# A change to a kernel

A Trainium2 kernel in raw Bass. Each change is traced through the code before it is run; then its result is given, and at the end why.

## The inputs

From the reference program:

~~~python
kernel_name = 'mk_decoder_preln_d2_seqx_r8_6fa470'
~~~

The reference program's inputs, by name, type and shape:

~~~text
x: float32 [16, 64, 128]
ctx_768: float32 [16, 64, 96]
mask_BxS2_bk0: bool [16, 64]
L0_attn_qkv_kernel: float32 [128, 384]
L0_attn_qkv_bias: float32 [1, 384]
L0_xattn_Wq: float32 [128, 128]
L0_xattn_bq: float32 [128]
L0_xattn_Wk: float32 [96, 128]
L0_xattn_bk: float32 [128]
L0_xattn_Wv: float32 [96, 128]
L0_xattn_bv: float32 [128]
L0_ffn_gate_w: float32 [8, 128]
L0_ffn_w1: float32 [8, 128, 128]
L0_ffn_b1: float32 [8, 128]
L0_ffn_w2: float32 [8, 128, 128]
L0_ffn_b2: float32 [8, 128]
L0_ffn_w3: float32 [8, 128, 128]
L0_ffn_b3: float32 [8, 128]
L0_ffn_sw1: float32 [128, 128]
L0_ffn_sb1: float32 [128]
L0_ffn_sw2: float32 [128, 128]
L0_ffn_sb2: float32 [128]
L0_ffn_sw3: float32 [128, 128]
L0_ffn_sb3: float32 [128]
L1_attn_A: float32 [32, 32]
L1_attn_B: float32 [32, 128]
L1_attn_C: float32 [128, 32]
L1_attn_gamma: float32 [128]
L1_attn_beta: float32 [128]
L1_xattn_W_q: float32 [128, 512]
L1_xattn_W_k: float32 [96, 512]
L1_xattn_W_v: float32 [96, 512]
L1_xattn_W_o: float32 [512, 128]
L1_xattn_b_o: float32 [128]
L1_ffn_Wg: float32 [128, 8]
L1_ffn_W1: float32 [8, 128, 256]
L1_ffn_W2: float32 [8, 256, 128]
~~~

## The kernel

This version passes the check below. Parts that the changes do not touch are left out, as marked.

~~~python
import concourse.bass as bass
from concourse import mybir
from contextlib import ExitStack
def decoder_kernel(nc: bass.Bass, w, out):
    fp32 = mybir.dt.float32
    bf16 = mybir.dt.bfloat16
    int32 = mybir.dt.int32
    uint8 = mybir.dt.uint8
    ALU = mybir.AluOpType
    ACT = mybir.ActivationFunctionType
    AX = mybir.AxisListType
    B, S, D = w["x"].shape
    DC = w["ctx_768"].shape[2]
    P = 128
    NT = B * S // P
    N = B * S
    HALF = N // 2
    EPS = 1e-5
    CH, HD = 16, 8
# ... lines 20 to 27 stand in the diff
    XATTN1_SCALE = DH1 ** -0.5
    NHP = H1 // 2
    E0 = 8
# ... lines 31 to 33 left out
    NS = 32
    BQ = P // NS
    ROUNDS = 6
# ... lines 37 to 39 left out
    HT = NT // 2
    HB = B // 2
    ctx = ExitStack()
    with ctx:
        def sb(name, shape, dt=fp32):
            return ctx.enter_context(nc.sbuf_tensor(name, shape, dt))
        def sem(name):
            return ctx.enter_context(nc.semaphore(name))
# ... lines 48 to 51 left out
        bank = [ctx.enter_context(nc.psum_tensor(f"bank{i}", [P, 512], fp32)) for i in range(8)]
        X = sb("X", [P, NT, D])
        XN = sb("XN", [P, NT, D])
        XT = sb("XT", [P, N])
# ... lines 56 to 59 left out
        CTXT = sb("CTXT", [DC, N])
        ident = sb("ident", [P, P])
        perm = sb("perm", [P, P], bf16)
        causal = sb("causal", [P, NPAIR, S], bf16)
        onesb = sb("onesb", [P, P], bf16)
        trib = sb("trib", [P, P], bf16)
# ... lines 66 to 69 left out
        cols = sb("cols", [P, 31])
        Wp = sb("Wp", [P, 3, D])
# ... lines 72 to 74 left out
        bv0 = sb("bv0", [P, D])
# ... lines 76 to 79 left out
        Bn = sb("Bn", [NS, D])
        Cn = sb("Cn", [P, BQ, NS])
        BT = sb("BT", [P, NS])
        CT = sb("CT", [P, BQ, D])
        Apow = sb("Apow", [P, ROUNDS, 2, P])
# ... lines 85 to 91 left out
        Wqkv = Wo1[:, 0:3, :].rearrange("p a d -> p (a d)")
        Wg = sb("Wg", [P, E1])
# ... lines 94 to 120 stand in the diff
        rO = sb("rO", [P, B, NPAIR])
        K0T = sb("K0T", [P, N])
# ... lines 123 to 144 left out
        add = sb("add", [P, E1], int32)
        eqb = sb("eqb", [P, NT, E1], bf16)
        ST = sb("ST", [P, 2, 2, S])
# ... lines 148 to 155 stand in the diff
        ld_x = pair_of("ld_x")
        ld_ctx = sem("ld_ctx")
        ld_vecs = sem("ld_vecs")
        ld_qkv = sem("ld_qkv")
        ld_x0 = sem("ld_x0")
        ld_bv = sem("ld_bv")
        ld_mask = sem("ld_mask")
        ld_ssm = sem("ld_ssm")
# ... lines 164 to 168 left out
        c_ident = sem("c_ident")
# ... lines 170 to 175 stand in the diff
        xn_ready = pair_of("xn_ready")
        xt_psum = pair_of("xt_psum")
        xt_ready = pair_of("xt_ready")
        prep_psum = sem("prep_psum")
        prep_act = sem("prep_act")
        v0_psum = sem("v0_psum")
        v0_ready = sem("v0_ready")
        mask_ready = sem("mask_ready")
        kv_psum = sem("kv_psum")
# ... lines 185 to 202 stand in the diff
        a_scores = sem("a_scores")
# ... lines 204 to 208 left out
        a_norm = sem("a_norm")
        o_psum = pair_of("o_psum")
        o_act = pair_of("o_act")
        o_dve = pair_of("o_dve")
# ... lines 213 to 235 left out
        f_h = sem("f_h")
# ... lines 237 to 242 left out
        s_gelu = pair_of("s_gelu")
# ... lines 244 to 271 left out
        def half(h):
            return slice(h * HALF, (h + 1) * HALF)
# ... lines 274 to 280 stand in the diff
            def tokens(ap):
                return ap.rearrange("b s d -> (b s) d").rearrange("(t p) d -> p t d", p=P)
            for h in range(2):
                sp.dma_start(X[:, tiles(h), :], tokens(w["x"])[:, tiles(h), :]).then_inc(ld_x[h], 16)
            sp.dma_start(Wqkv[:, :], w["L0_attn_qkv_kernel"]).then_inc(ld_qkv, 16)
            sp.dma_start(vecs[0:3, :].rearrange("s (c e) -> s c e", e=HD),
                         w["L0_attn_qkv_bias"].rearrange("o (c s e) -> (o s) c e", s=3, e=HD)).then_inc(ld_vecs, 16)
            for row, name in ((3, "L0_xattn_bq"), (4, "L0_xattn_bk"), (13, "L0_ffn_sb1"), (22, "L0_ffn_sb3")):
                sp.dma_start(vecs[row:row + 1, :], w[name].unsqueeze(0)).then_inc(ld_vecs, 16)
            for row, name in ((5, "L0_ffn_b1"), (14, "L0_ffn_b3"), (23, "L0_ffn_gate_w")):
                sp.dma_start(vecs[row:row + 8, :], w[name]).then_inc(ld_vecs, 16)
            sp.dma_start(CTX[:, :, :], tokens(w["ctx_768"])).then_inc(ld_ctx, 16)
# ... lines 293 to 320 stand in the diff
                sp.dma_start(o_d[h, :, :].rearrange("(c e) (b s) -> e b c s", e=HD, s=S)
                             .rearrange("e b c s -> (e b) c s"), OT2).then_inc(st_o[h], 16)
# ... lines 323 to 331 stand in the diff
                                     ).then_inc(ld_f1, 16)
            for t in range(NT):
                sp.wait_ge(m_done, t + 1)
                sp.dma_start(out.rearrange("b s d -> (b s) d")[t * P:(t + 1) * P, :], X[:, t, :]
                             ).then_inc(st_out, 16)
            sp.wait_ge(st_out, 16 * NT)
        @block.gpsimd
        def _(pool):
            nc.gpsimd.memset(ident[:, :], 0.0).then_inc(c_zero, 1)
            nc.gpsimd.memset(magic[:, :], 0x5f3759df).then_inc(c_magic, 1)
            pool.wait_ge(c_zero, 1)
# ... lines 343 to 362 stand in the diff
            nc.gpsimd.tensor_copy(perm[:, :].rearrange("k (g c t) -> k g c t", g=2, c=CH),
                                  ident[:, :].rearrange("k (g t c) -> k g c t", g=2, c=CH)).then_inc(c_misc, 1)
            for e in range(E0):
# ... lines 366 to 372 stand in the diff
                nc.gpsimd.affine_select(out=part, in_=part, compare_op=ALU.is_ge, fill=-1.0e38, base=0,
                                        pattern=[[0, NPAIR], [-1, S]], channel_multiplier=1).then_inc(c_misc, 1)
            pool.wait_ge(c_misc, 4 + E0 + 2)
            nc.gpsimd.affine_select(out=trib[:, :], in_=trib[:, :], compare_op=ALU.is_gt, fill=0.0, base=0,
                                    pattern=[[1, P]], channel_multiplier=-1).then_inc(c_misc, 1)
# ... lines 378 to 386 stand in the diff
                pool.dma_start(dst[:, E0, :], w[one]).then_inc(ld_f0, 16)
# ... lines 388 to 393 left out
            for dst, name in ((gamma, "L1_attn_gamma"), (beta, "L1_attn_beta"), (bo, "L1_xattn_b_o")):
                pool.dma_start(dst[:, :], w[name].partition_broadcast(P)).then_inc(ld_rows, 16)
# ... lines 396 to 407 left out
            for t in range(NT):
                if t % HT == 0:
                    h = t // HT
                    pool.wait_ge(xn_ready[h], 5 * HT)
                    rows = X[:, h * HT:(h + 1) * HT, :]
# ... lines 413 to 416 left out
        C_MISC = 4 + E0 + 2 + 1 + 2
        @block.tensor
        def _(pe):
            mm = nc.tensor.matmul
# ... lines 421 to 429 left out
            pe.wait_ge(c_ident, 1)
            pe.wait_ge(ld_vecs, 128)
            nc.tensor.transpose(bank[4][:, 0:31], vecs[:, :], ident[0:31, 0:31]).then_inc(prep_psum, 1)
            pe.wait_ge(c_wp, 1)
            pe.wait_ge(prep_act, 1)
# ... lines 435 to 446 stand in the diff
                for t in range(HT):
# ... lines 448 to 454 stand in the diff
            pe.wait_ge(ld_x0, 48)
# ... lines 456 to 480 stand in the diff
                    pe.wait_ge(pow_ready, 1)
                if n >= 3:
# ... lines 483 to 497 stand in the diff
                    last = nc.tensor.transpose(bank[3 + n % 2][:, p4 * P:(p4 + 1) * P],
                                               Es[:, n % 3, p4 * P:(p4 + 1) * P], ident[:, :])
                last.then_inc(a_tr, 1)
# ... lines 501 to 508 stand in the diff
                    first = (4 * n + p4) * 2 * VW
                    last = mm(bank[5][:, p4 * VN:(p4 + 1) * VN],
                              PTs[:, n % 2, p4 * P:(p4 + 1) * P], att[:, first:first + VN], start=True, stop=True)
                last.then_inc(a_pv, 1)
# ... lines 513 to 520 stand in the diff
                    if pair % 4 == 3:
# ... lines 522 to 529 stand in the diff
                if h == 0:
                    pe.wait_ge(o_act[0], 1)
# ... lines 532 to 554 left out
            def cross0_values(h):
                pe.wait_ge(b_trc[h], 1)
                pe.wait_ge(v0_ready, 2)
                for i in range(HB):
                    u, o, r, t = i // 4, (i // 2) % 2, i % 2, i // 2
                    first = h * HALF + 2 * P + u * P + o * S
# ... lines 561 to 576 left out
            def up0_first(h, e):
# ... lines 578 to 584 stand in the diff
                    pe.wait_ge(f_silu, i - 1)
                mm(bank[i % 2][:, :], W1a[:, e, :], XT[:, half(h)], start=True, stop=True).then_inc(f_h1, 1)
            def up0_third(h, e):
                i = (E0 + 1) * h + e
                if i >= 2:
                    pe.wait_ge(f_h, i - 1)
                mm(bank[2 + i % 2][:, :], W3a[:, e, :], XT[:, half(h)], start=True, stop=True).then_inc(f_h3, 1)
# ... lines 592 to 594 left out
            def down0(h, e):
# ... lines 596 to 602 left out
                for t in range(HT):
                    dst = bank[4 + i % 2][:, t * P:(t + 1) * P]
                    tt = h * HT + t
                    last = mm(dst, hid0[:, i % 2, t * P:(t + 1) * P], W2a[:, e, :], start=True, stop=not shared)
                    if shared:
                        last = mm(dst, combT[:, tt * P:(tt + 1) * P], b2a[:, :], start=False, stop=True)
                last.then_inc(f_out, 1)
# ... lines 610 to 624 stand in the diff
                    tile = HT * h + i
                    last = mm(bank[kv_bank(j)][:, :], CTXT[:, tile * P:(tile + 1) * P], Wv1[:, :], start=True, stop=True)
                last.then_inc(kv_psum, 1)
            def inject(h):
                pe.wait_ge(xt_ready[h], 4)
                for q in range(BQ):
                    first = h * HALF + q * 2 * S
# ... lines 632 to 634 left out
            def widen(h, r):
                k = 2 ** r
                pe.wait_ge(s_state[h], r + 1)
                dst = bank[7][:, 0:2 * S].rearrange("p (b s) -> p b s", s=S)[:, :, k:S]
                mm(dst, Apow[:, r, 1, :], ST[:, h, :, 0:S - k], start=False, stop=(r == ROUNDS - 1),
                   skip_group_check=True).then_inc(s_psum[h], 1)
# ... lines 641 to 646 left out
            def queries1(h, i):
# ... lines 648 to 652 left out
                mm(bank[4 + 2 * h + i % 2][:, :], Wq1[:, i * P:(i + 1) * P], XT[:, half(h)], start=True, stop=True
                   ).then_inc(c_q[h], 1)
# ... lines 655 to 661 stand in the diff
                bias = per_col(maskrow[0:1, t * P:(t + 1) * P], NHP)
                mm(dst[:, :], onesb[0:1, :], bias, start=True, stop=False, skip_group_check=True)
# ... lines 664 to 740 left out
            def prefix():
# ... lines 742 to 744 left out
                for t in range(NT - 1):
                    last = mm(bank[7][:, (t + 1) * E1:NT * E1], onesb[:, :], per_col(eqb[:, t, :], NT - 1 - t),
                              start=False, stop=(t == NT - 2), skip_group_check=True)
                last.then_inc(r_pre, 1)
# ... lines 749 to 773 stand in the diff
            gate(0)
# ... lines 775 to 794 left out
            for e in range(E0 + 1):
# ... lines 796 to 816 left out
                    widen(0, 3)
# ... lines 818 to 831 stand in the diff
                queries1(0, i)
# ... lines 833 to 843 stand in the diff
                    transpose_probs1(t - 1)
# ... lines 845 to 851 stand in the diff
# ... lines 852 to 873 left out
        def _(act):
            AF = nc.scalar.activation
# ... lines 876 to 899 stand in the diff
            act.wait_ge(prep_psum, 4)
            act.wait_ge(c_fill, 4)
            AF(BT[:, :], bank[2][:, 0:NS], ACT.Copy)
            for q in range(BQ):
                rows = slice(q * NS, (q + 1) * NS)
                AF(CT[rows, q, :], bank[2][rows, NS:NS + P], ACT.Copy)
            AF(Apow[:, 0, 1, :], bank[2][:, NS + P:NS + 2 * P], ACT.Copy).then_inc(pow_ready, 1)
# ... lines 907 to 921 stand in the diff
                AF(Es[:, n % 3, :], Es[:, n % 3, :], ACT.Exp, scale=ATTN_SCALE).then_inc(a_exp, 1)
            def copy_probs(n):
# ... lines 924 to 926 left out
                AF(PTs[:, n % 2, :], bank[3 + n % 2][:, :], ACT.Copy).then_inc(a_trc, 1)
# ... lines 928 to 958 left out
            def weigh0(h, e):
# ... lines 960 to 964 left out
                for t in range(HT):
                    tt = HT * h + t
                    last = AF(part0[:, i % 2, t, :], bank[4 + i % 2][:, t * P:(t + 1) * P], ACT.Copy,
                              scale=comb[:, tt, e:e + 1])
                last.then_inc(f_part, 1)
            def keys_values1(j):
                h, i = j // 8, (j % 8) // 2
                act.wait_ge(kv_psum, j + 1)
                dst = K1T[:, i, half(h)] if j % 2 == 0 else V1[:, HT * h + i, :]
                AF(dst, bank[kv_bank(j)][:, :], ACT.Copy).then_inc(kv_ready, 1)
# ... lines 975 to 996 left out
            def gelu(e, f, h):
# ... lines 998 to 1001 left out
                AF(hid[:, e % 2, f, half(h)], bank[i % 4][:, :], ACT.Gelu).then_inc(m_gelu, 1)
            def copy_ys(e, h):
                act.wait_ge(m_down, 2 * e + h + 1)
                AF(ys[:, e, tiles(h), :], bank[4 + h][:, :].rearrange("p (t d) -> p t d", d=D), ACT.Copy
                   ).then_inc(m_ys, 1)
# ... lines 1007 to 1026 stand in the diff
            for e in range(1, E0 + 1):
# ... lines 1028 to 1042 left out
            for e in range(E0 + 1):
# ... lines 1044 to 1048 left out
                weigh0((0, 1)[e > 0], (e - 1) % (E0 + 1))
# ... lines 1050 to 1072 stand in the diff
                    copy_probs1(t - 1)
# ... lines 1074 to 1095 left out
        def _(dve):
            V = nc.vector
            steps = [0]
            def then(ins):
                steps[0] += 1
                ins.then_inc(v_step, 1)
                dve.wait_ge(v_step, steps[0])
# ... lines 1103 to 1158 left out
            dve.wait_ge(c_magic, 1)
# ... lines 1160 to 1195 stand in the diff
                o = o.rearrange("p q (r v) -> p q r v", r=2)
                then(V.reciprocal(rO[:, n, :].rearrange("p (q r) -> p q r", r=2), o[:, :, :, 2 * HD]))
                inv = rO[:, n, :].rearrange("p (q r) -> p q r", r=2)
                for g2 in range(2):
                    rows = slice(g2 * S, (g2 + 1) * S)
# ... lines 1201 to 1213 left out
            def outputs_by_feature(h):
# ... lines 1215 to 1221 left out
                last.then_inc(o_dve[h], 1)
            def add_attention(h):
# ... lines 1224 to 1238 stand in the diff
                e = E0s[:, h * HALF:h * HALF + 2 * P].rearrange("p (a s) -> p a s", s=S)
                then(V.tensor_reduce(sm[:, NT + h, 0, 0:4], s, AX.X, ALU.max))
                V.tensor_tensor(e, s, per_row(sm[:, NT + h, 0, 0:4], S), ALU.subtract).then_inc(b_sub[h], 1)
            def cross0_prob(h):
# ... lines 1243 to 1246 left out
                V.tensor_tensor(e, e, per_row(sm[:, NT + h, 2, 0:4], S), ALU.mult).then_inc(b_prob[h], 1)
# ... lines 1248 to 1394 left out
            for n in range(B + 4):
                if n >= 4:
# ... lines 1397 to 1417 stand in the diff
            ln_moments(1, 1)
# ... lines 1419 to 1549 left out
~~~

## The check

Each version is built for the chip and then run in the instruction-level simulator with its race detector on. The run must end, and the outputs must be finite and agree with the reference within bounds. A version can fail by a data race, a semaphore race, a deadlock, NaN or inf, wrong values, a read of memory that it has not written, or a refusal by the build. The simulator fills memory that was never written with NaN and refuses most reads of bytes that still belong to an earlier tile. The race detector takes semaphore waits and drains, with what follows from them, as order. Queue order serves between TensorE's matmuls and transposes, except in the row-tile case below; on another engine it does not order a compute instruction's write after an earlier compute instruction's read, whatever the distance. It also counts as data races, when nothing orders them, two engines on one PSUM bank and 32-partition quadrant, reads included; two matmuls from different row tiles of one tiling mode into one bank and quadrant; and two Pool instructions in which different Q7 cores both read or both write the same 16 partitions, the cores being counted from each operand's start partition. A wait on an engine's compute instruction covers its earlier compute instructions. Most reads of SBUF or PSUM bytes last written under another tensor's name are refused, padding included.

## Change 1, to the kernel above

~~~diff
--- before.py
+++ after.py
@@ -20,8 +20,7 @@
     GT = S // CH
     NPAIR = S // (2 * GT)
     VW = 2 * HD + 1
-    VN = 6 * VW
-    TERMS = 9
+    VN = 2 * VW
     ATTN_SCALE = 1.0 / (2.0 * D) ** 0.5
     XATTN0_SCALE = 1.0 / float(D) ** 0.5
     H1, DH1 = 8, 64
@@ -94,27 +93,31 @@
         Wb = sb("Wb", [P, 2 * E1 * F1 * P])
         W1b = Wb[:, 0:E1 * F1 * P].rearrange("p (e f) -> p e f", e=E1)
         W2b = Wb[:, E1 * F1 * P:].rearrange("p (e k d) -> p e k d", e=E1, d=D)
-        QS = Wb[:, 0:3 * N].bitcast(bf16).rearrange("p (s a n) -> p s a n", s=2, a=3)
+        KH = Wb[:, 0:N].rearrange("p (c n t) -> p n c t", c=CH, t=GT)
+        VH = Wb[:, N:2 * N].rearrange("p (c n t) -> p n c t", c=CH, t=GT)
+        QA = Wb[:, 2 * N:4 * N].rearrange("p (n g a) -> p n g a", g=2, a=S)
         masku = sb("masku", [P, N], uint8)
         maskf = sb("maskf", [P, N])
         maskrow = sb("maskrow", [1, N], bf16)
         CTXTM = maskf[0:DC, :]
         QKVT = sb("QKVT", [P, 3, N])
         big = sb("big", [P, 16 * N])
-        Q9 = big[0:TERMS * HD, 0:8 * N].bitcast(bf16).rearrange("p (h n) -> p h n", h=2)
-        K9 = big[0:TERMS * HD, 8 * N:].bitcast(bf16).rearrange("p (h n) -> p h n", h=2)
+        VD = big[:, 0:2 * N].rearrange("p (n r a) -> p n r a", r=2, a=S)
+        KB = big[:, 8 * N:].rearrange("p (a n k) -> p a n k", a=NPAIR, k=S)
         K1T = big[:, 0:4 * N].rearrange("p (a n) -> p a n", n=N)
         V1 = big[:, 4 * N:8 * N].rearrange("p (t n) -> p t n", t=NT)
         ys = big[:, 8 * N:].rearrange("p (e t d) -> p e t d", e=E1, d=D)
         V2 = sb("V2", [P, CH, S])
+        QH = V2[:, :, :].rearrange("p c s -> p (c s)").rearrange("p (c n t) -> p n c t", c=CH, t=GT)
         VB = B * NPAIR * VW
-        VP = VB + VN - 2 * VW
+        VP = VB
         att = sb("att", [P, VP + 2 * N])
         Vb = att[:, 0:VB].rearrange("p (b q r v) -> p b q r v", b=B, r=2, v=VW)
         Opos = att[:, VP:VP + N].rearrange("p (h a e b) -> p h a e b", h=2, a=NPAIR, e=HD)
-        V2r = att[:, VP + N:VP + 2 * N].rearrange("p (q g r c t) -> p q g r c t", g=2, r=2, t=GT, c=CH)
         OT2 = att[0:S, VP + N:VP + 2 * N].rearrange("p (c s) -> p c s", s=S)
         OT = sb("OT", [P, N])
+        pairs = sb("pairs", [P, NPAIR])
+        evens = sb("evens", [P, 2])
         mx0 = sb("mx0", [P, B, NPAIR])
         Es = sb("Es", [P, 3, 512])
         PTs = sb("PTs", [P, 2, 512])
@@ -148,8 +151,7 @@
         GA = QKVT[:, 2, :].rearrange("p (t d) -> p t d", d=D)
         GB = XN[:, :, :]
         nanm = QKVT[:, 1, :].bitcast(int32).rearrange("p (t d) -> p t d", d=D)
-        qk_d = nc.dram_tensor("qk_scratch", [2, 2, 3, HD, CH, HALF], bf16).ap()
-        v_d = nc.dram_tensor("v_scratch", [P, N], fp32).ap()
+        qkv_d = [nc.dram_tensor(f"{name}_scratch", [P, N], fp32).ap() for name in ("q", "k", "v")]
         o_d = nc.dram_tensor("o_scratch", [2, P, HALF], fp32).ap()
         def pair_of(name):
             return [sem(f"{name}_a"), sem(f"{name}_b")]
@@ -170,6 +172,7 @@
         c_magic = sem("c_magic")
         c_azero = sem("c_azero")
         c_fill = sem("c_fill")
+        c_heads = sem("c_heads")
         c_wp = sem("c_wp")
         c_misc = sem("c_misc")
         v_step = sem("v_step")
@@ -185,18 +188,22 @@
         kv_ready = sem("kv_ready")
         pow_psum = sem("pow_psum")
         pow_ready = sem("pow_ready")
-        qk_psum = sem("qk_psum")
-        qk_copied = sem("qk_copied")
-        qk_rest = sem("qk_rest")
-        qk_mid = sem("qk_mid")
-        qk_low = sem("qk_low")
-        v_psum = sem("v_psum")
+        p_psum = pair_of("p_psum")
+        k_copied = sem("k_copied")
+        q_copied = sem("q_copied")
         v_copied = sem("v_copied")
-        st_qk = [pair_of("st_q"), pair_of("st_k")]
-        ld_qk = pair_of("ld_qk")
+        st_k = sem("st_k")
+        st_q = sem("st_q")
         st_v = sem("st_v")
-        ld_v2 = sem("ld_v2")
-        v_order = sem("v_order")
+        ld_kh = sem("ld_kh")
+        ld_qh = sem("ld_qh")
+        ld_vh = sem("ld_vh")
+        kb_dve = sem("kb_dve")
+        kb_act = sem("kb_act")
+        kb_pool = sem("kb_pool")
+        qa_dve = sem("qa_dve")
+        vd_pool = sem("vd_pool")
+        vd_act = sem("vd_act")
         v2_psum = sem("v2_psum")
         vb_act = sem("vb_act")
         vb_dve = sem("vb_dve")
@@ -274,7 +281,7 @@
         def tiles(h):
             return slice(h * HT, (h + 1) * HT)
         def kv_bank(j):
-            return j % 4 if j < 13 else 6 + j % 2
+            return 2 + j % 4 if j < 8 else j % 4
         SEARCH = BITS // STEP
         @block.sync
         def _(sp):
@@ -293,28 +300,16 @@
             sp.dma_start(Wk0[:, :], w["L0_xattn_Wk"]).then_inc(ld_x0, 16)
             sp.dma_start(Wv0[:, :], w["L0_xattn_Wv"]).then_inc(ld_x0, 16)
             sp.dma_start(Wq0[:, :], w["L0_xattn_Wq"]).then_inc(ld_x0, 16)
-            for h in range(2):
-                for s in range(2):
-                    sp.wait_ge(qk_low, 2 * h + s + 1)
-                    for a in range(3):
-                        sp.dma_start(qk_d[s, h, a, :, :, :].rearrange("e c n -> c e n"),
-                                     QS[:, s, a, half(h)]).then_inc(st_qk[s][h], 16)
-                if h == 0:
-                    sp.wait_ge(v_copied, 2)
-                    sp.dma_start(v_d, QKVT[:, 2, :]).then_inc(st_v, 16)
-                for s in range(2):
-                    sp.wait_ge(st_qk[s][h], 48)
-                    parts = qk_d[s, h, :, :, :, :].rearrange("a e c n -> a e (c n)")
-                    for j in range(3):
-                        for first, last, at in (((0, 3, 0),) if s == 0 or j == 0 else ((j, 3, 0), (0, j, 3 - j))):
-                            rows = slice((3 * j + at) * HD, (3 * j + at + last - first) * HD)
-                            dst = (Q9, K9)[s][rows, h, :]
-                            sp.dma_start(dst, parts[first:last, :, :].rearrange("a e n -> (a e) n")
-                                         ).then_inc(ld_qk[h], 16)
-                    if h == 0 and s == 0:
-                        sp.wait_ge(st_v, 16)
-                        sp.dma_start(V2[:, :, :], v_d.rearrange("(c e) (b s) -> e b c s", e=HD, s=S)
-                                     .rearrange("e b c s -> (e b) c s")).then_inc(ld_v2, 16)
+            def by_head(s):
+                return qkv_d[s].rearrange("(c e) (h x) -> e h c x", e=HD, x=S).rearrange("e h c x -> (e h) c x")
+            for s, copied, stored in ((1, k_copied, st_k), (0, q_copied, st_q), (2, v_copied, st_v)):
+                sp.wait_ge(copied, 2)
+                sp.dma_start(qkv_d[s], QKVT[:, s, :]).then_inc(stored, 16)
+            for s, stored, dst, loaded in ((1, st_k, Wb[:, 0:N], ld_kh),
+                                           (0, st_q, V2[:, :, :].rearrange("p c s -> p (c s)"), ld_qh),
+                                           (2, st_v, Wb[:, N:2 * N], ld_vh)):
+                sp.wait_ge(stored, 16)
+                sp.dma_start(dst.rearrange("p (c x) -> p c x", x=S), by_head(s)).then_inc(loaded, 16)
             for h in range(2):
                 sp.wait_ge(o_act[h], 1)
                 sp.wait_ge(o_dve[h], 1)
@@ -323,9 +318,8 @@
                 sp.wait_ge(st_o[h], 16)
                 sp.dma_start(OT[:, half(h)], o_d[h, :, :]).then_inc(ld_o[h], 16)
                 if h == 0:
-                    for s in range(2):
-                        for part_h in range(2):
-                            sp.wait_ge(st_qk[s][part_h], 48)
+                    sp.wait_ge(a_scores, B)
+                    sp.wait_ge(v2_psum, 4)
                     sp.dma_start(W1b, w["L1_ffn_W1"].rearrange("e d f -> d e f")).then_inc(ld_f1, 16)
                     for e in range(E1):
                         sp.dma_start(W2b[:, e, :, :], w["L1_ffn_W2"][e, :, :].rearrange("(k p) d -> p k d", p=P)
@@ -343,20 +337,14 @@
             nc.gpsimd.affine_select(out=ident[:, :], in_=ident[:, :], compare_op=ALU.not_equal, fill=1.0, base=0,
                                     pattern=[[-1, P]], channel_multiplier=1).then_inc(c_ident, 1)
             nc.gpsimd.memset(Apow[:, 0, 0, :], 0.0).then_inc(c_azero, 1)
-            pool.wait_ge(ld_qkv, 16)
-            nc.gpsimd.tensor_copy(Wp[:, :, :].rearrange("d s (c e) -> d c s e", e=HD),
-                                  Wqkv[:, :].rearrange("d (c s e) -> d c s e", s=3, e=HD)).then_inc(c_wp, 1)
-            pool.wait_ge(c_azero, 1)
-            for q in range(BQ):
-                pool.dma_start(Apow[q * NS:(q + 1) * NS, 0, 0, q * NS:(q + 1) * NS], w["L1_attn_A"]
-                               ).then_inc(ld_ssm, 16)
-                pool.dma_start(Cn[:, q, :], w["L1_attn_C"]).then_inc(ld_ssm, 16)
-            pool.dma_start(Bn[:, :], w["L1_attn_B"]).then_inc(ld_ssm, 16)
-            pool.dma_start(bv0[:, :], w["L0_xattn_bv"].partition_broadcast(P)).then_inc(ld_bv, 16)
-            nc.gpsimd.memset(causal[:, :, :], 0.0).then_inc(c_fill, 1)
-            nc.gpsimd.memset(trib[:, :], 1.0).then_inc(c_fill, 1)
             nc.gpsimd.memset(att[:, 0:VP], 0.0).then_inc(c_fill, 1)
             nc.gpsimd.memset(CT[:, :, :], 0.0).then_inc(c_fill, 1)
+            nc.gpsimd.memset(causal[:, :, :], 0.0).then_inc(c_fill, 1)
+            pool.wait_ge(xn_ready[1], HT)
+            pool.dma_start(bv0[:, :], w["L0_xattn_bv"].partition_broadcast(P)).then_inc(ld_bv, 16)
+            pool.dma_start(masku[:, :], w["mask_BxS2_bk0"].rearrange("b s -> (b s)").partition_broadcast(P)
+                           ).then_inc(ld_mask, 16)
+            nc.gpsimd.memset(trib[:, :], 1.0).then_inc(c_fill, 1)
             nc.gpsimd.iota(jconst[:, :, :], pattern=[[1, NC], [0, E1]], base=1, channel_multiplier=0).then_inc(c_misc, 1)
             nc.gpsimd.memset(onesb[:, :], 1.0).then_inc(c_misc, 1)
             pool.wait_ge(c_ident, 1)
@@ -366,7 +354,6 @@
                 nc.gpsimd.memset(em8[:, :, e], float(e - E0)).then_inc(c_misc, 1)
             nc.gpsimd.memset(comb[:, :, E0], 1.0).then_inc(c_misc, 1)
             pool.wait_ge(c_fill, 4)
-            pool.wait_ge(c_wp, 1)
             for g2 in range(2):
                 pool.wait_ge(c_misc, 4 + E0 + g2)
                 part = causal[g2 * S:(g2 + 1) * S, :, :]
@@ -378,9 +365,12 @@
             for p2 in range(2):
                 pool.wait_ge(c_misc, 4 + E0 + 3 + p2)
                 nc.gpsimd.memset(Vb[p2 * S:(p2 + 1) * S, :, :, p2, 2 * HD], 1.0).then_inc(c_misc, 1)
-            pool.wait_ge(ld_qk[1], 128)
-            pool.dma_start(masku[:, :], w["mask_BxS2_bk0"].rearrange("b s -> (b s)").partition_broadcast(P)
-                           ).then_inc(ld_mask, 16)
+            pool.wait_ge(c_heads, 1)
+            pool.wait_ge(ld_kh, 16)
+            nc.gpsimd.tensor_scalar(KB[:, NPAIR - 1, :, :].rearrange("p n (c t) -> p n c t", t=GT), KH,
+                                    pairs[:, NPAIR - 1:NPAIR], None, ALU.mult).then_inc(kb_pool, 1)
+            pool.wait_ge(ld_vh, 16)
+            nc.gpsimd.tensor_copy(VD[:, :, 0, :].rearrange("p n (c t) -> p n c t", t=GT), VH).then_inc(vd_pool, 1)
             for dst, name, one in ((W1a, "L0_ffn_w1", "L0_ffn_sw1"), (W3a, "L0_ffn_w3", "L0_ffn_sw3"),
                                    (W2a, "L0_ffn_w2", "L0_ffn_sw2")):
                 pool.dma_start(dst[:, 0:E0, :], w[name].rearrange("e d f -> d e f")).then_inc(ld_f0, 16)
@@ -435,12 +425,9 @@
             for h in range(2):
                 transpose_xn(0, h, h)
                 pe.wait_ge(xt_ready[h], 1)
-                if h == 1:
-                    for g in range(2):
-                        mm(bank[6 + g][:, :], Wp[:, 2, :], XT[:, half(g)], start=True, stop=True).then_inc(v_psum, 1)
-                for s in range(2):
-                    mm(bank[2 + 2 * h + s][:, :], Wp[:, s, :], XT[:, half(h)].rearrange("d (g t) -> d t g", t=GT),
-                       start=True, stop=True).then_inc(qk_psum, 1)
+                for i, s in enumerate((1, 0, 2)):
+                    mm(bank[2 + 3 * h + i][:, :], Wp[:, s, :], XT[:, half(h)], start=True, stop=True
+                       ).then_inc(p_psum[h], 1)
             pe.wait_ge(ld_ctx, 16)
             for h in range(2):
                 pe.wait_ge(xt_ready[h], 1)
@@ -448,7 +435,7 @@
                     last = nc.tensor.transpose(bank[h][0:DC, t * P:(t + 1) * P], CTX[:, HT * h + t, :], ident[:, :])
                 last.then_inc(prep_psum, 1)
             pe.wait_ge(ld_ssm, 144)
-            pe.wait_ge(qk_copied, 1)
+            pe.wait_ge(k_copied, 1)
             nc.tensor.transpose(bank[2][:, 0:NS], Bn[:, :], ident[0:NS, 0:NS])
             nc.tensor.transpose(bank[2][:, NS:NS + P], Cn[:, :, :].rearrange("p q n -> p (q n)"), ident[:, :])
             nc.tensor.transpose(bank[2][:, NS + P:NS + 2 * P], Apow[:, 0, 0, :], ident[:, :]).then_inc(prep_psum, 1)
@@ -456,25 +443,24 @@
             pe.wait_ge(prep_act, 3)
             for h in range(2):
                 mm(bank[h][:, :], Wk0[:, :], CTXT[:, half(h)], start=True, stop=True).then_inc(prep_psum, 1)
+            pe.wait_ge(q_copied, 2)
             pe.wait_ge(v_copied, 2)
             for h in range(2):
                 for t in range(HT):
                     last = mm(bank[6 + h][:, t * P:(t + 1) * P], CTXT[:, (HT * h + t) * P:(HT * h + t + 1) * P],
                               Wv0[:, :], start=True, stop=True)
                 last.then_inc(v0_psum, 1)
-            pe.wait_ge(v_order, 4)
-            pe.wait_ge(v0_ready, 2)
-            for g2 in range(2):
-                for p4 in range(4):
-                    src = V2r[:, p4, g2, :, :, :].rearrange("p r c t -> p (r c t)")
-                    last = nc.tensor.transpose(bank[6 + g2][:, p4 * P:(p4 + 1) * P], src, ident[:, :])
+            def transpose_values(g):
+                if g == 0:
+                    pe.wait_ge(vd_pool, 1)
+                    pe.wait_ge(vd_act, 1)
+                if g == 2:
+                    pe.wait_ge(v0_ready, 2)
+                for i in range(4):
+                    last = nc.tensor.transpose(bank[4 + g][:, i * P:(i + 1) * P],
+                                               VD[:, 4 * g + i, :, :].rearrange("p r a -> p (r a)"), ident[:, :])
                 last.then_inc(v2_psum, 1)
-            def head_cols(t, n, pair, g2):
-                head = (n % HB) * 2 * NPAIR + 2 * pair + g2
-                return t[:, n // HB, :].rearrange("p (s g) -> p s g", s=S)[:, :, head]
             def scores(n):
-                if n % HB == 0:
-                    pe.wait_ge(ld_qk[n // HB], 128)
                 if n == 0:
                     pe.wait_ge(c_misc, C_MISC)
                     pe.wait_ge(prep_act, 5)
@@ -483,15 +469,17 @@
                     pe.wait_ge(a_sub, n - 2)
                 dst = bank[n % 3]
                 mm(dst[:, :], perm[:, :], causal[:, :, :].rearrange("p a (t c) -> p a c t", c=CH), start=True,
-                   stop=False, skip_group_check=True)
-                for pair in range(NPAIR):
-                    for g2 in range(2):
-                        last = mm(dst[g2 * S:(g2 + 1) * S, pair * S:(pair + 1) * S], head_cols(Q9, n, pair, g2),
-                                  head_cols(K9, n, pair, g2), start=False, stop=(pair == NPAIR - 1),
-                                  skip_group_check=True)
-                last.then_inc(a_scores, 1)
+                   stop=False)
+                if n == 0:
+                    pe.wait_ge(kb_dve, 4)
+                    pe.wait_ge(kb_act, 3)
+                    pe.wait_ge(kb_pool, 1)
+                    pe.wait_ge(qa_dve, 2)
+                mm(dst[:, :], QA[:, n, :, :].rearrange("p g a -> p (g a)"), KB[:, :, n, :], start=False, stop=True).then_inc(a_scores, 1)
             def transpose_probs(n):
                 pe.wait_ge(a_exp, n + 1)
+                if n == 1:
+                    pe.wait_ge(vb_act, 2)
                 if n >= 2:
                     pe.wait_ge(a_trc, n - 1)
                 for p4 in range(4):
@@ -501,8 +489,8 @@
             def weigh_values(n):
                 pe.wait_ge(a_trc, n + 1)
                 if n == 0:
-                    pe.wait_ge(vb_act, 2)
-                    pe.wait_ge(vb_dve, 2)
+                    pe.wait_ge(vb_act, 4)
+                    pe.wait_ge(vb_dve, 4)
                 if n >= 1:
                     pe.wait_ge(a_norm, n)
                 for p4 in range(4):
@@ -513,8 +501,7 @@
             def outputs_by_feature(h):
                 pe.wait_ge(a_norm, HB * (h + 1))
                 if h == 0:
-                    pe.wait_ge(vb_act, 2)
-                    pe.wait_ge(vb_dve, 2)
+                    pe.wait_ge(pow_ready, ROUNDS)
                 for pair in range(NPAIR):
                     last = nc.tensor.transpose(bank[(6, 0)[h] + pair // 4][0:S, (pair % 4) * P:(pair % 4 + 1) * P],
                                                Opos[:, h, pair, :, :].rearrange("p e b -> p (e b)"), ident[:, :])
@@ -522,8 +509,10 @@
                         last.then_inc(o_psum[h], 1)
             def power(r):
                 pe.wait_ge(pow_ready, r)
-                mm(bank[3][:, 0:P], Apow[:, r - 1, 1, :], Apow[:, r - 1, 0, :], start=True, stop=True)
-                mm(bank[3][:, P:2 * P], Apow[:, r - 1, 0, :], Apow[:, r - 1, 1, :], start=True, stop=True
+                if r == 1:
+                    pe.wait_ge(vb_dve, 4)
+                mm(bank[7][:, 0:P], Apow[:, r - 1, 1, :], Apow[:, r - 1, 0, :], start=True, stop=True)
+                mm(bank[7][:, P:2 * P], Apow[:, r - 1, 0, :], Apow[:, r - 1, 1, :], start=True, stop=True
                    ).then_inc(pow_psum, 1)
             def outputs_by_token(h):
                 pe.wait_ge(ld_o[h], 16)
@@ -578,7 +567,9 @@
                 i = (E0 + 1) * h + e
                 if i == 0:
                     pe.wait_ge(ld_f0, 128)
-                    pe.wait_ge(a_norm, B)
+                    pe.wait_ge(o_act[1], 1)
+                    pe.wait_ge(o_dve[1], 1)
+                    pe.wait_ge(kv_ready, 8)
                 if e == 0:
                     pe.wait_ge(xt_ready[h], 3)
                 if i >= 2:
@@ -610,15 +601,12 @@
             def keys_values1(j):
                 h, i = j // 8, (j % 8) // 2
                 if j == 0:
-                    pe.wait_ge(f_h, 2 * (E0 + 1))
                     pe.wait_ge(ld_x1, 64)
                     pe.wait_ge(mask_ready, 3)
-                if 4 <= j < 13:
+                if j == 8:
+                    pe.wait_ge(f_h, 2 * (E0 + 1))
+                if 4 <= j < 8 or j >= 12:
                     pe.wait_ge(kv_ready, j - 3)
-                if j == 14:
-                    pe.wait_ge(s_gelu[1], 1)
-                if j == 15:
-                    pe.wait_ge(kv_ready, 14)
                 if j % 2 == 0:
                     last = mm(bank[kv_bank(j)][:, :], Wk1[:, i * P:(i + 1) * P], CTXTM[:, half(h)], start=True, stop=True)
                 else:
@@ -655,7 +643,7 @@
             def scores1(t):
                 if t % HT == 0:
                     pe.wait_ge(c_qc[t // HT], 4)
-                    pe.wait_ge(kv_ready, 13 if t == 0 else 16)
+                    pe.wait_ge(kv_ready, 16)
                 if t >= 2:
                     pe.wait_ge(c_sub, t - 1)
                 dst = bank[t % 2]
@@ -749,25 +737,33 @@
             for n in range(B + 3):
                 if n < B:
                     scores(n)
+                if n == 2:
+                    for g in range(4):
+                        transpose_values(g)
                 if 2 <= n < B + 2:
                     transpose_probs(n - 2)
                 if n >= 3:
                     weigh_values(n - 3)
+                if 5 <= n < 5 + ROUNDS - 1:
+                    power(n - 4)
                 if n == HB + 3:
                     outputs_by_feature(0)
-                if n == B + 1:
+                if n == B:
                     outputs_by_token(0)
             outputs_by_feature(1)
-            power(1)
             transpose_xn(1, 0, 7)
-            power(2)
+            keys_values1(0)
+            keys_values1(1)
             cross0_q(0)
+            keys_values1(2)
+            keys_values1(3)
             cross0_scores(0)
-            power(3)
+            keys_values1(4)
+            keys_values1(5)
             cross0_transpose(0)
-            power(4)
+            keys_values1(6)
             cross0_values(0)
-            power(5)
+            keys_values1(7)
             outputs_by_token(1)
             transpose_xn(2, 0, 7)
             up0(0, 0)
@@ -818,14 +814,14 @@
                 if e == 6:
                     read_out(0)
                 down0(1, e)
-            for j in range(8):
+            for j in range(8, 11):
                 keys_values1(j)
             transpose_xn(3, 1, 7)
             inject(1)
             for r in range(ROUNDS):
                 widen(1, r)
                 if r < 5:
-                    keys_values1(8 + r)
+                    keys_values1(11 + r)
             read_out(1)
             transpose_xn(4, 0, 7)
             for i in range(4):
@@ -833,11 +829,6 @@
             for t in range(NT + 3):
                 if t < NT:
                     scores1(t)
-                if t == 1:
-                    for j in range(13, 15):
-                        keys_values1(j)
-                if t == 2:
-                    keys_values1(15)
                 if 2 <= t < NT + 2:
                     weigh_values1(t - 2)
                 if 1 <= t < NT + 1:
@@ -845,7 +836,6 @@
                 if t >= 3:
                     project_out(t - 3)
                 if t == HT - 1:
-                    pe.wait_ge(kv_ready, 16)
                     transpose_xn(4, 1, 6)
                     for i in range(4):
                         queries1(1, i)
@@ -876,24 +866,32 @@
             def copy_xt(n, h, b):
                 act.wait_ge(xt_psum[h], n + 1)
                 AF(XT[:, half(h)], bank[b][:, :], ACT.Copy).then_inc(xt_ready[h], 1)
+            act.wait_ge(c_azero, 1)
+            for q in range(BQ):
+                act.dma_start(Apow[q * NS:(q + 1) * NS, 0, 0, q * NS:(q + 1) * NS], w["L1_attn_A"]
+                              ).then_inc(ld_ssm, 16)
+                act.dma_start(Cn[:, q, :], w["L1_attn_C"]).then_inc(ld_ssm, 16)
+            act.dma_start(Bn[:, :], w["L1_attn_B"]).then_inc(ld_ssm, 16)
+            act.wait_ge(ld_qkv, 16)
+            AF(Wp[:, :, :].rearrange("d s (c e) -> d c s e", e=HD),
+               Wqkv[:, :].rearrange("d (c s e) -> d c s e", s=3, e=HD), ACT.Copy).then_inc(c_wp, 1)
             act.wait_ge(prep_psum, 1)
             AF(cols[:, :], bank[4][:, 0:31], ACT.Copy).then_inc(prep_act, 1)
             copy_xt(0, 0, 0)
             act.wait_ge(prep_act, 1)
-            def mid_part(i):
-                act.wait_ge(qk_rest, i + 1)
-                AF(QS[:, i % 2, 1, half(i // 2)], OT[:, (i % 2) * HALF:(i % 2 + 1) * HALF], ACT.Copy
-                   ).then_inc(qk_mid, 1)
-            for i in range(4):
-                h, s = i // 2, i % 2
-                act.wait_ge(qk_psum, i + 1)
-                AF(QKVT[:, s, half(h)], bank[2 + i][:, :], ACT.Identity, bias=cols[:, s:s + 1])
-                AF(QS[:, s, 0, half(h)], bank[2 + i][:, :], ACT.Identity, bias=cols[:, s:s + 1]).then_inc(qk_copied, 1)
-                if i == 1:
-                    copy_xt(0, 1, 1)
-                if i in (1, 3):
-                    mid_part(i - 1)
-                    mid_part(i)
+            def by_head(bank_i):
+                return bank[bank_i][:, :].rearrange("p (n h t) -> p n h t", h=CH, t=GT)
+            def head_rows(s, h):
+                return QKVT[:, s, :].rearrange("p (h n t) -> p n h t", h=CH, t=GT)[:, h * HB:(h + 1) * HB, :, :]
+            act.wait_ge(p_psum[0], 1)
+            AF(head_rows(1, 0), by_head(2), ACT.Identity, bias=cols[:, 1:2]).then_inc(k_copied, 1)
+            copy_xt(0, 1, 1)
+            act.wait_ge(p_psum[0], 3)
+            AF(head_rows(2, 0), by_head(4), ACT.Identity, bias=cols[:, 2:3]).then_inc(v_copied, 1)
+            act.wait_ge(p_psum[1], 1)
+            AF(head_rows(1, 1), by_head(5), ACT.Identity, bias=cols[:, 1:2]).then_inc(k_copied, 1)
+            act.wait_ge(p_psum[1], 3)
+            AF(head_rows(2, 1), by_head(7), ACT.Identity, bias=cols[:, 2:3]).then_inc(v_copied, 1)
             for h in range(2):
                 act.wait_ge(prep_psum, 2 + h)
                 AF(CTXT[:, half(h)], bank[h][0:DC, :], ACT.Copy).then_inc(prep_act, 1)
@@ -907,15 +905,26 @@
             for h in range(2):
                 act.wait_ge(prep_psum, 5 + h)
                 AF(K0T[:, half(h)], bank[h][:, :], ACT.Identity, bias=cols[:, 4:5]).then_inc(prep_act, 1)
-            act.wait_ge(v2_psum, 1)
-            act.wait_ge(c_misc, C_MISC)
-            for p2 in range(2):
-                AF(Vb[p2 * S:(p2 + 1) * S, :, :, p2, 0:HD].rearrange("p b q e -> p q e b"),
-                   bank[6][p2 * S:(p2 + 1) * S, :].rearrange("p (q e b) -> p q e b", q=4, e=HD), ACT.Copy
-                   ).then_inc(vb_act, 1)
+            act.wait_ge(c_heads, 1)
+            act.wait_ge(ld_kh, 16)
+            for a in range(4, 7):
+                AF(KB[:, a, :, :].rearrange("p n (c t) -> p n c t", t=GT), KH, ACT.Copy, scale=pairs[:, a:a + 1]
+                   ).then_inc(kb_act, 1)
+            act.wait_ge(ld_vh, 16)
+            AF(VD[:, :, 1, :].rearrange("p n (c t) -> p n c t", t=GT), VH, ACT.Copy).then_inc(vd_act, 1)
+            def value_blocks(g):
+                act.wait_ge(v2_psum, g + 1)
+                act.wait_ge(c_misc, C_MISC)
+                for r in range(2):
+                    rows = slice(r * S, (r + 1) * S)
+                    for g2 in range(2):
+                        last = AF(Vb[rows, 4 * g:4 * g + 4, :, r, g2 * HD:(g2 + 1) * HD],
+                                  bank[4 + g][rows, :].rearrange("p (n e q r g) -> p n q r g e", n=4, e=HD, r=2, g=2
+                                                                 )[:, :, :, r, g2, :], ACT.Copy)
+                    last.then_inc(vb_act, 1)
             def power(r):
                 act.wait_ge(pow_psum, r)
-                AF(Apow[:, r, :, :], bank[3][:, 0:2 * P].rearrange("p (a n) -> p a n", a=2), ACT.Copy
+                AF(Apow[:, r, :, :], bank[7][:, 0:2 * P].rearrange("p (a n) -> p a n", a=2), ACT.Copy
                    ).then_inc(pow_ready, 1)
             def exponentials(n):
                 act.wait_ge(a_sub, n + 1)
@@ -1007,20 +1016,28 @@
             for n in range(B + 2):
                 if n < B:
                     exponentials(n)
+                if n == 1:
+                    value_blocks(0)
+                    value_blocks(2)
                 if n >= 1 and n - 1 < B:
                     copy_probs(n - 1)
+                if 5 <= n < 5 + ROUNDS - 1:
+                    power(n - 4)
                 if n == HB + 4:
                     outputs_by_feature(0)
             outputs_by_feature(1)
-            power(1)
             copy_xt(1, 0, 7)
+            keys_values1(0)
+            keys_values1(1)
             cross0_q(0)
-            power(2)
-            power(3)
+            keys_values1(2)
+            keys_values1(3)
             cross0_exp(0)
+            keys_values1(4)
+            keys_values1(5)
             cross0_copy(0)
-            power(4)
-            power(5)
+            keys_values1(6)
+            keys_values1(7)
             copy_xt(2, 0, 7)
             gate_exp(0)
             silu(0, 0)
@@ -1050,23 +1067,18 @@
                 if e == 3:
                     gate_copy(1)
             weigh0(1, E0)
-            for j in range(8):
+            for j in range(8, 11):
                 keys_values1(j)
             copy_xt(3, 1, 7)
-            for j in range(8, 13):
+            for j in range(11, 16):
                 keys_values1(j)
             gelu_states(1)
             copy_xt(4, 0, 7)
             for i in range(4):
                 queries1(0, i)
             for t in range(NT + 2):
-                if t == 1:
-                    for j in range(13, 15):
-                        keys_values1(j)
                 if t < NT:
                     exponentials1(t)
-                if t == 2:
-                    keys_values1(15)
                 if t >= 2:
                     copy_values1(t - 2)
                 if 1 <= t < NT + 1:
@@ -1160,36 +1172,50 @@
             for h in range(2):
                 dve.wait_ge(ld_x[h], 16)
                 layernorm(0, h)
-            for i in range(4):
-                h, s = i // 2, i % 2
-                dve.wait_ge(qk_copied, i + 1)
-                rest = OT[:, s * HALF:(s + 1) * HALF]
-                if i >= 2:
-                    dve.wait_ge(qk_low, i - 1)
-                V.tensor_tensor(rest, QKVT[:, s, half(h)], QS[:, s, 0, half(h)], ALU.subtract).then_inc(qk_rest, 1)
-                dve.wait_ge(qk_mid, i + 1)
-                V.tensor_tensor(QS[:, s, 2, half(h)], rest, QS[:, s, 1, half(h)], ALU.subtract).then_inc(qk_low, 1)
-                if i == 1:
-                    for g in range(2):
-                        dve.wait_ge(v_psum, g + 1)
-                        V.tensor_scalar(QKVT[:, 2, half(g)], bank[6 + g][:, :], cols[:, 2:3], None, ALU.add
-                                        ).then_inc(v_copied, 1)
+            dve.wait_ge(c_ident, 1)
+            heads = ident[:, :].rearrange("p (e a g) -> p e a g", e=HD, g=2)
+            then(V.tensor_reduce(pairs[:, :], heads.rearrange("p e a g -> p a e g"), AX.XY, ALU.add))
+            V.tensor_reduce(evens[:, :], heads.rearrange("p e a g -> p g e a"), AX.XY, ALU.add).then_inc(c_heads, 1)
+            for h in range(2):
+                dve.wait_ge(prep_act, 1)
+                dve.wait_ge(p_psum[h], 2)
+                V.tensor_scalar(QKVT[:, 0, :].rearrange("p (h n t) -> p n h t", h=CH, t=GT)[:, h * HB:(h + 1) * HB, :, :],
+                                bank[3 + 3 * h][:, :].rearrange("p (n h t) -> p n h t", h=CH, t=GT),
+                                cols[:, 0:1], None, ALU.add).then_inc(q_copied, 1)
+            def mask_context():
+                dve.wait_ge(ld_mask, 16)
+                V.tensor_copy(maskf[:, :], masku[:, :]).then_inc(mask_ready, 1)
+                dve.wait_ge(mask_ready, 1)
+                V.tensor_scalar(maskrow[:, :], maskf[0:1, :], 1.0, 2.0 ** 127, ALU.subtract, ALU.mult
+                                ).then_inc(mask_ready, 1)
+                dve.wait_ge(mask_ready, 2)
+                dve.wait_ge(prep_act, 3)
+                V.tensor_tensor(CTXTM, CTXT[:, :], CTXTM, ALU.mult).then_inc(mask_ready, 1)
+            mask_context()
             dve.wait_ge(ld_bv, 16)
             for h in range(2):
                 dve.wait_ge(v0_psum, h + 1)
                 V.tensor_tensor(V0[:, tiles(h), :], bank[6 + h][:, :].rearrange("p (t d) -> p t d", d=D),
                                 per_col(bv0[:, :], HT), ALU.add).then_inc(v0_ready, 1)
-            dve.wait_ge(ld_v2, 16)
+            dve.wait_ge(c_heads, 1)
+            dve.wait_ge(ld_kh, 16)
+            for a in range(4):
+                V.tensor_scalar(KB[:, a, :, :].rearrange("p n (c t) -> p n c t", t=GT), KH, pairs[:, a:a + 1], None,
+                                ALU.mult).then_inc(kb_dve, 1)
+            dve.wait_ge(ld_qh, 16)
             for g2 in range(2):
-                for p2 in range(2):
-                    src = V2[:, :, :].rearrange("p c (q r g t) -> p q r g c t", r=2, g=2, t=GT)[:, :, p2, g2, :, :]
-                    V.tensor_copy(V2r[:, :, g2, p2, :, :], src).then_inc(v_order, 1)
-            dve.wait_ge(v2_psum, 2)
-            dve.wait_ge(c_misc, C_MISC)
-            for p2 in range(2):
-                V.tensor_copy(Vb[p2 * S:(p2 + 1) * S, :, :, p2, HD:2 * HD].rearrange("p b q e -> p q e b"),
-                              bank[7][p2 * S:(p2 + 1) * S, :].rearrange("p (q e b) -> p q e b", q=4, e=HD)
-                              ).then_inc(vb_dve, 1)
+                V.tensor_scalar(QA[:, :, g2, :].rearrange("p n (c t) -> p n c t", t=GT), QH, evens[:, g2:g2 + 1], None,
+                                ALU.mult).then_inc(qa_dve, 1)
+            def value_blocks(g):
+                dve.wait_ge(v2_psum, g + 1)
+                dve.wait_ge(c_misc, C_MISC)
+                for r in range(2):
+                    rows = slice(r * S, (r + 1) * S)
+                    for g2 in range(2):
+                        last = V.tensor_copy(Vb[rows, 4 * g:4 * g + 4, :, r, g2 * HD:(g2 + 1) * HD],
+                                             bank[4 + g][rows, :].rearrange("p (n e q r g) -> p n q r g e", n=4, e=HD, r=2,
+                                                                            g=2)[:, :, :, r, g2, :])
+                    last.then_inc(vb_dve, 1)
             def normalise(n):
                 dve.wait_ge(a_pv, n + 1)
                 o = bank[5][:, 0:4 * VN].rearrange("p (q v) -> p q v", q=4)[:, :, 0:2 * VW]
@@ -1224,15 +1250,6 @@
                 dve.wait_ge(x_psum[h], 1)
                 then(V.tensor_tensor(X[:, tiles(h), :], bank[6][:, :].rearrange("p (t d) -> p t d", d=D),
                                      X[:, tiles(h), :], ALU.add))
-            def mask_context():
-                dve.wait_ge(ld_mask, 16)
-                V.tensor_copy(maskf[:, :], masku[:, :]).then_inc(mask_ready, 1)
-                dve.wait_ge(mask_ready, 1)
-                V.tensor_scalar(maskrow[:, :], maskf[0:1, :], 1.0, 2.0 ** 127, ALU.subtract, ALU.mult
-                                ).then_inc(mask_ready, 1)
-                dve.wait_ge(mask_ready, 2)
-                dve.wait_ge(prep_act, 3)
-                V.tensor_tensor(CTXTM, CTXT[:, :], CTXTM, ALU.mult).then_inc(mask_ready, 1)
             def cross0_sub(h):
                 dve.wait_ge(b_scores[h], 1)
                 s = bank[6][:, 0:2 * P].rearrange("p (a s) -> p a s", s=S)
@@ -1397,21 +1414,23 @@
                     normalise(n - 4)
                 if n < B:
                     subtract_max(n)
+                if n == 2:
+                    value_blocks(1)
+                    value_blocks(3)
                 if n == HB + 4:
                     outputs_by_feature(0)
-                if n == B + 1:
+                if n == B:
                     add_attention(0)
                     ln_moments(1, 0)
-                if n == B + 2:
+                if n == B + 1:
                     root_guess(0)
                     root_third(0)
-                if n == B + 3:
+                if n == B + 2:
                     root_second(0)
             ln_apply(1, 0)
             outputs_by_feature(1)
             cross0_sub(0)
             cross0_prob(0)
-            mask_context()
             cross0_add(0)
             layernorm(2, 0)
             add_attention(1)
~~~

### Trace

1. Hunks in order.
- Constants: `VN = 2 * VW` = 34, `VP = VB`. From the shapes: S=64, GT=4, NPAIR=8, N=1024, B=16, HALF=512, NT=8, HB=8.
- Views: `KH`, `VH`, `QA` in `Wb` (cols 0:1024, 1024:2048, 2048:4096); `VD` = `big[:,0:2048]`, `KB` = `big[:,8192:]`; `QH` in `V2`; new `pairs`, `evens`.
- DRAM `qkv_d`; new semaphores; `kv_bank`: j<8 gives banks 2..5.
- SP: store and reload of q, k, v; the W1b/W2b load waits on `a_scores`, `v2_psum`.
- Pool: memsets reordered, mask load early, `KB[7]`, `VD[0]`; the ssm DMAs and the `Wp` copy move to ACT.
- PE: projections into banks 2..7, `transpose_values` into 4..7, one score matmul, `power` into bank 7, `keys_values1(0..7)` moved early.
- ACT and DVE: matching evacuations, `value_blocks`, early `mask_context`.

2. Projections. h=0: k→bank 2, q→3, v→4; h=1: k→5, q→6, v→7. Does v overwrite bank 4 before `cols` is read? PE has `pe.wait_ge(prep_act, 1)` first. ACT reads 2, 4, 5, 7 after `p_psum` 1 and 3; DVE reads 3 and 6 after `p_psum[h]` 2. No bank has two readers. Reuse: bank 2 after `k_copied` 1, banks 6 and 7 after `q_copied` 2 and `v_copied` 2. `v_copied` 2 is the last ACT evacuation, so it also covers banks 4 and 5.

3. Matmul operands. `mm(dst, QA[:, n] (g a), KB[:, :, n, :])`: lhsT [128,128] fp32, rhs [128,8,64] = 512 columns, one bank. B=16 matches `QA`: 2048 = n·2·64 gives n=16; `KB`: 8192 = 8·16·64. The accumulation group is now a bf16 matmul (`perm`, `causal`, `start=True`) followed by an fp32 one, both over the full bank and all 128 partitions, with `skip_group_check` dropped. The written bits are consistent: the start clears them, the first write sets all, the second adds. Whether the group check minds mixed dtypes cannot be read from the printed lines.

4. `Wb` overwrite by W1b. `a_scores` B implies PE passed `qa_dve` 2, `kb_dve` 4, `kb_act` 3, `kb_pool` 1; `v2_psum` 4 implies `vd_pool`, `vd_act`. All readers of KH, VH and QA are covered. `Wqkv` lies in `Wo1`; ACT's read is signalled by `c_wp`, and `pool.wait_ge(c_wp, 1)` is gone. Pool later waits on `ld_kh`, which follows `st_k`, `k_copied`, `p_psum`, and PE's `c_wp` wait, so the Pool DMAs after line 378 stay behind that read.

5. `c_fill` order is now att, CT, causal, trib. The printed waiters (Pool, ACT) use 4, the full count. `ld_ssm`: 2·BQ+1 = 9 DMAs = 144, all on ACT now, matching the wait; `act.wait_ge(c_azero, 1)` orders the memset. Is there a cycle through `pool.wait_ge(xn_ready[1], HT)`? DVE's layernorm(0,·) needs `c_magic` and `ld_x`, both earlier; its body is left out. ACT waits `c_fill` 4 only after that. No cycle shows.

6. Pool pairs without waits. `memset(Vb...)` on partitions 64:128 for p2=1 is followed by `tensor_scalar(KB...)` over 0:128, writing. The memset starts at partition 64, so counted from the operand's start, core 0 writes partitions 64–79, while in `tensor_scalar` core 4 writes them. Is there order? Between them stand `wait_ge(c_heads,1)` and `wait_ge(ld_kh,16)`. `c_heads` follows only `c_ident`. `ld_kh` follows `k_copied` 2, which follows PE projections and ACT copies; none of those waits on `c_misc`: PE waits `c_misc` first in `scores(0)`, ACT and DVE in `value_blocks`. So nothing orders `memset(Vb[64:128])` (the `c_misc` increment number 17) before `tensor_scalar(KB)`. In the old code only DMAs followed this memset among the printed lines, until later instructions behind `xn_ready`. The check names two Pool instructions in which different cores both write the same 16 partitions; the bytes are in different tensors (`att`, `big`). The old code kept waits such as `pool.wait_ge(c_misc, 4 + E0 + 3 + p2)` between the two Vb memsets (partitions 0:64 and 64:128) and `c_wp` before the causal selects, which touch other tensors. That shows the author guarding partition-offset Pool instructions against full-width ones regardless of bytes: the p2=0 wait at 15 covers `trib`, and the wait at 16 before p2=1 covers everything earlier. The same guard is missing after p2=1. The Trainium skill, GPSIMD Engine Reference, states that consecutive Pool instructions are no barrier between cores. The rule as the check words it applies here: both write partitions 64–127 with different cores, unordered. The following `tensor_copy(VD)` has the same exposure.

7. Does the removed `c_wp` wait open the causal select? `c_fill` 4 and `c_misc` 12+g2 cover every earlier Pool compute instruction, and the Wp copy has left Pool. Closed.

8. Bank use in the attention loop. PE at n=2: `transpose_values` writes banks 4, 5, then 6, 7 after `v0_ready` 2. `transpose_probs(0)` writes bank 3 (q half 0 read covered by `q_copied` 2); `transpose_probs(1)` writes bank 4 after `vb_act` 2 = `value_blocks(0)` done. `weigh_values(0)` writes bank 5 after `vb_dve` 4. `power(1)` writes bank 7 after `vb_dve` 4. ACT at n=1 waits `v2_psum` 3; PE reaches it after `scores(2)`, which needs no `a_sub`. DVE at n=2 waits likewise. No deadlock. ACT reads 4, 6; DVE 5, 7.

9. `power`: PE r=1..5 at n=5..9 waits `pow_ready` r; ACT power(r) at n=r+4 after `copy_probs(n-1)`, which needs PE's `transpose_probs(n-1)` at PE trip n+1. PE trip 6: `transpose_probs(4)` precedes `power(2)`, so ACT trip 5 finishes `power(1)`. `outputs_by_feature(0)` at trip 11 waits `pow_ready` 6, given at ACT trip 9, needing `transpose_probs(8)` from PE trip 10. It closes.

10. Early `keys_values1(0..7)` in banks 2,3,4,5,2,.. and `big`. K1T overwrites `VD` on ACT after `kv_psum`, PE-ordered after the transposes. Bank 2 (scores 14, read by DVE `subtract_max`), 3 and 4 (ACT `copy_probs`), 5 (DVE `normalise`): `outputs_by_feature(1)` waits `a_norm` 16, which covers them. `up0_first` waits `kv_ready` 8 for banks 2..5. j=8..11 use banks 0..3 after `f_h` 18; j≥12 wait `kv_ready` j−3. The banks of the cross0 functions are partly left out. `ys` over `KB` comes much later.

11. `maskf` is written early with no printed alias; `maskrow`, `CTXTM` waits are intact. `Vb` writes follow `c_misc` 17 and the att memset.

12. Weighing. The riskiest finding is step 6: an offset Pool memset and the new full-width Pool writes, unordered on every schedule, which the check's Q7 rule counts if it is independent of bytes. Layout errors in the new head views and a build refusal rank below, unproven. The forecast is a data race reported at the Pool `tensor_scalar` into `KB`.

Verdict before the run: it fails with a data race (chance of passing: 36 in 100).

### Result

The version failed with a data race.

~~~text
RaceCondition: Serialization hazard (Pool instruction with Q7 core 0 writing SBUF partitions 64-79 then Pool instruction with Q7 core 4 writing SBUF partitions 64-79): the earlier instruction is Pool instruction #32 and engine Pool is only synchronized with Pool instructions through #31 when the current instruction issues; two Q7 cores both reading, or both writing, the same 16 SBUF partitions at the same time can corrupt data and hang the Pool engine (seen on trn2 hardware). Make the Pool engine wait for the earlier instruction's completion before it issues the current one.
Earlier instruction:
I-160 :  PL Memset wait:S[c_misc]>=16 out=[dt.float32@att_set+270369:[[4224, 64], [34, 64]]] mode=Const constant=1065353216  update:S[c_misc]++1
Current instruction:
I-163 :  PL TensorScalarPtr wait:S[ld_kh]>=16 out=[dt.float32@big_set+15360:[[16384, 128], [1, 1024]]] in=[dt.float32@Wb_set:[[4096, 128], [4, 16], [64, 16], [1, 4]], dt.float32@pairs_set+7:[[8, 128], [1, 1]]] op0=AluOpType.mult reverse0=False op1=AluOpType.bypass reverse1=False apply_transpose=False is_tensor_scalar_addr=False is_scalar_tensor_tensor=False is_tensor_tensor_scan=False negate_second_output=False  update:S[kb_pool]++1
~~~

## Trying a fix

Step 6 found this fault. Earlier I-160 is the memset of `Vb` from partition 64, whose core 0 covers 64-79; current I-163 is `tensor_scalar` into `KB[:, NPAIR - 1]`, whose core 4 covers them. I-160 waits for 16 and raises `c_misc` to 17, which Pool never awaits.

~~~diff
--- before.py
+++ after.py
@@ -366,4 +366,5 @@
                 pool.wait_ge(c_misc, 4 + E0 + 3 + p2)
                 nc.gpsimd.memset(Vb[p2 * S:(p2 + 1) * S, :, :, p2, 2 * HD], 1.0).then_inc(c_misc, 1)
+            pool.wait_ge(c_misc, 4 + E0 + 5)
             pool.wait_ge(c_heads, 1)
             pool.wait_ge(ld_kh, 16)
~~~

The count 4 + E0 + 5 is 17, reached only when the second `Vb` memset completes, so both full-width Pool instructions follow it. All its increments come from earlier Pool instructions, so the wait adds no cycle. `KB` and `VD` both start at partition 0 and agree on cores. The main risk is a hidden fault: the early `keys_values1` calls and banks 2 to 5 beside the left-out cross0 functions, or the order of operands in the new views. Chance of passing: 66 in 100.

The patched version passed the check.

The run confirms that a wait for 17 on `c_misc` clears the reported race and that no other hazard was hidden behind it in the simulator; the patched version was not run on a chip. The patch cures the fault: the wait ends only when the second `Vb` memset has completed. It gives up only the overlap of that memset with the later Pool work. No printed place needs a further mend. The forecast's worry over cross0 functions rested on left-out lines.

## Why change 1 failed

The rule that decides the case comes from the message and the check's text: two Pool instructions in which different Q7 cores both read, or both write, the same 16 partitions need a wait or an explicit drain between them. Here both write, and into different tensors. The message reports corruption and hangs on trn2.

The memset also stands in the original kernel. There, DMAs follow it in the printed lines, and later Pool work sits behind waits for `xn_ready[h]`, likely downstream of the `C_MISC` waits.

The trace in hindsight. Step 6 decided it, with the right pair, cores and partitions. One phrase there is false: "`c_heads` follows only `c_ident`"; DVE also passes `c_magic` and `ld_x[h]` first, neither of which covers the memset. Its claim that nothing before `ld_kh` waits on `c_misc` crossed left-out lines (`transpose_xn`, `layernorm`); "through #31" confirms it. Step 1's sizes were inferred; the printed strides 4224 and 16384 agree. Steps 5 and 10 also rested on left-out bodies. Step 11's "no printed alias" is false as worded: `CTXTM = maskf[0:DC, :]` is printed, but it is written behind the `mask_ready` waits, so nothing turned on it. The result settles step 12's condition: the rule ignores bytes. The patched version keeps step 3's bf16-then-fp32 group and the head views, so the build and simulator accept them. The exposure of the `VD` copy, which step 6 also named, is closed by the same wait, since the copy comes later in Pool's order.

To carry over. When a Pool compute instruction is added or moved, count the cores of each operand from its start partition, and compare them with those of the Pool instructions before and after it. Where different cores both read, or both write, the same 16 partitions, check that Pool drains, or waits for something that follows the earlier instruction's completion, before it issues the later one, even if the two touch different tensors. That may be the earlier instruction's own semaphore count, or a later one that implies it.
